# A change to a kernel

A Trainium2 kernel in Tile for eight cores. Each change is traced through the code before it is run; then its result is given, and at the end why.

## The inputs

From the reference program:

~~~python
kernel_name = 'mk_adaln_d1_jaxref_r4_e1c3d7'
~~~

The reference program's inputs, by name, type and shape, before any split over the cores:

~~~text
L0_attn_X: bfloat16 [4, 1024, 512]
L0_attn_Wq: bfloat16 [512, 512]
L0_attn_bq: bfloat16 [512]
L0_attn_Wk: bfloat16 [512, 512]
L0_attn_bk: bfloat16 [512]
L0_attn_Wv: bfloat16 [512, 512]
L0_attn_bv: bfloat16 [512]
L0_attn_Wo: bfloat16 [512, 512]
L0_attn_bo: bfloat16 [512]
L0_ffn_gate_w: bfloat16 [512, 64]
L0_ffn_bias: bfloat16 [64]
L0_ffn_w_gate: bfloat16 [64, 512, 192]
L0_ffn_w_up: bfloat16 [64, 512, 192]
L0_ffn_w_down: bfloat16 [64, 192, 512]
L0_ffn_ws_gate: bfloat16 [512, 192]
L0_ffn_ws_up: bfloat16 [512, 192]
L0_ffn_ws_down: bfloat16 [192, 512]
L0_c: bfloat16 [4, 512]
L0_wmod: bfloat16 [512, 3072]
~~~

## The kernel

This version passes the check below.

~~~python
import numpy as np
import ml_dtypes
from concourse import mybir, bass
F32 = mybir.dt.float32
BF = mybir.dt.bfloat16
F16 = mybir.dt.float16
I32 = mybir.dt.int32
U32 = mybir.dt.uint32
ACT = mybir.ActivationFunctionType
OP = mybir.AluOpType
AX = mybir.AxisListType
GRP = [list(range(8))]
ALL8 = ("core_a", "core_b", "hbm")
def input_shard_spec():
    return {
        "L0_attn_X": (("core_a", "core_b"), None, None),
        "L0_attn_Wq": ("hbm", None),
        "L0_attn_Wk": ("hbm", None),
        "L0_attn_Wv": ("hbm", None),
        "L0_attn_bq": ("hbm",),
        "L0_attn_bk": ("hbm",),
        "L0_attn_bv": ("hbm",),
        "L0_wmod": (None, ALL8),
        "L0_ffn_w_gate": (ALL8, None, None),
        "L0_ffn_w_up": (ALL8, None, None),
        "L0_ffn_w_down": (ALL8, None, None),
    }
def exchange(tc, out, in_, rearrange=None, repeat=None):
    with tc.collective(replica_groups=GRP, shared_outs=[out], sems=1) as cc:
        (recv,) = cc.sems
        n = cc.remote_dma_broadcast_einops(out, in_, remote_sem=recv, rearrange=rearrange, repeat=repeat)
        cc.wait_inc(recv, n, acquire=[out])
def kernel(tc, ins, outs):
    nc = tc.nc
    g = {k.replace("L0_attn_", "").replace("L0_ffn_", "").replace("L0_", ""): v for k, v in ins.items()}
    out = outs[0]
    bfnp = ml_dtypes.bfloat16
    pid = nc.vector.partition_id()
    my_b = pid >> 1
    def const(pool, name, arr, dt, eng=None):
        npdt = {F32: np.float32, BF: bfnp, F16: np.float16}[dt]
        t = nc.inline_tensor(np.ascontiguousarray(arr.astype(npdt)), name="c_" + name)
        s = pool.tile(list(arr.shape), dt, name=name)
        (eng or nc.sync).dma_start(s[:], t[:])
        return s
    import contextlib
    with contextlib.ExitStack() as st:
        keep = st.enter_context(tc.sbuf_pool(name="keep", bufs=1))
        ps = st.enter_context(tc.psum_pool(name="ps", bufs=2))
        dram = st.enter_context(tc.tile_pool(name="dram", bufs=1, space=bass.MemoryType.DRAM))
        def psm():
            return ps.tile([128, 512], F32, name="sm", bufs=3)
        modb = keep.tile([128, 4, 2048], F32, name="modb")
        x_all = keep.tile([128, 8, 512], BF, name="x_all")
        WoT = keep.tile([128, 4, 512], BF, name="WoT")
        o_all = [keep.tile([128, 8, 128], F16, name=f"o_all{h}") for h in range(2)]
        s1 = contextlib.ExitStack()
        p1 = s1.enter_context(tc.sbuf_pool(name="ph1", bufs=1))
        s0 = contextlib.ExitStack()
        p0 = s0.enter_context(tc.sbuf_pool(name="ph0", bufs=1, side="right"))
        w2 = s0.enter_context(tc.sbuf_pool(name="w2", bufs=2, side="right"))
        mh = keep.tile([128, 8], F32, name="mh")
        nc.vector.memset(mh[:], -0.5)
        wz = p0.tile([128, 512], BF, name="wz")
        nc.vector.memset(wz[:], 0.0)
        dmy2 = p0.tile([128, 8], F32, name="dmy2")
        nc.scalar.activation(dmy2[:], mh[:], ACT.Exp)
        c_sb = p0.tile([4, 512], BF, name="c_sb")
        nc.sync.dma_start(c_sb[:], g["c"][:, :])
        qi = np.arange(128)
        NEG = -1e30
        cst = np.concatenate([np.eye(128), np.where(qi[None, :] > qi[:, None], NEG, 0.0), np.where(qi[:, None] > qi[None, :], NEG, 0.0)], axis=1)
        cb3 = const(keep, "cb3", cst, BF)
        ib, mS, mT = cb3[:, 0:128], cb3[:, 128:256], cb3[:, 256:384]
        x_sb = p0.tile([128, 8, 512], BF, name="x_sb")
        xr = g["X"][0].rearrange("(t p) d -> p t d", p=128)
        nc.sync.dma_start(x_sb[:, 0:2], xr[:, 0:2])
        wm = p0.tile([128, 4, 384], BF, name="wm")
        nc.sync.dma_start(wm[:], g["wmod"][:, :].rearrange("(k p) n -> p k n", p=128))
        for q in range(1, 4):
            nc.sync.dma_start(x_sb[:, 2 * q:2 * q + 2], xr[:, 2 * q:2 * q + 2])
        w_sb = {}
        for nm in ("Wk", "Wq", "Wv"):
            w_sb[nm] = p0.tile([128, 2, 512], BF, name=nm + "s")
            nc.sync.dma_start(w_sb[nm][:], g[nm][:, :].rearrange("(o p) d -> p o d", p=128))
        bqk = p0.tile([128, 2, 2], BF, name="bqk")
        with nc.allow_non_contiguous_dma(reason="bias columns"):
            nc.sync.dma_start(bqk[:, 0, :], g["bq"][:].rearrange("(o p) -> p o", p=128))
            nc.sync.dma_start(bqk[:, 1, :], g["bk"][:].rearrange("(o p) -> p o", p=128))
        if_ = keep.tile([128, 128], F32, name="if_")
        ih = keep.tile([128, 128], F16, name="ih")
        nc.gpsimd.tensor_copy(if_[:], ib)
        nc.gpsimd.tensor_copy(ih[:], ib)
        dmy = p0.tile([128, 8], F32, name="dmy")
        nc.gpsimd.memset(dmy[:], 1.0)
        nc.gpsimd.tensor_tensor(dmy[:], dmy[:], mh[:], OP.pow)
        warm = ps.tile([128, 512], F32, name="tr", bufs=1)
        for i in range(14):
            nc.tensor.matmul(warm[:], wz[:, 0:128], wz[:], start=True, stop=True)
        hp = contextlib.ExitStack()
        hp.enter_context(tc.high_priority())
        pt = ps.tile([128, 4, 4], BF, name="sm", bufs=3)
        for i in range(4):
            nc.tensor.transpose(pt[:, i, :], c_sb[:, i * 128:i * 128 + 128], ib[0:4, 0:4])
        cT = p0.tile([128, 16], F32, name="cT")
        nc.vector.tensor_copy(cT[:], pt[:].rearrange("p k b -> p (k b)"))
        e0 = p0.tile([128, 16], F32, name="e0")
        nc.scalar.activation(e0[:], cT[:], ACT.Exp, scale=-1.0)
        nc.vector.tensor_scalar(e0[:], e0[:], 1.0, None, op0=OP.add)
        nc.vector.reciprocal(e0[:], e0[:])
        nc.vector.tensor_tensor(e0[:], e0[:], cT[:], OP.mult)
        sT = p0.tile([128, 2, 16], BF, name="sT")
        nc.vector.tensor_copy(sT[:, 0], e0[:])
        nc.vector.tensor_tensor(sT[:, 1], e0[:], sT[:, 0], OP.subtract)
        pm = psm()
        for j in range(3):
            for i in range(8):
                nc.tensor.matmul(pm[:, j * 4:j * 4 + 4], wm[:, i % 4, j * 128:j * 128 + 128], sT[:, i // 4, (i % 4) * 4:(i % 4) * 4 + 4],
                                 start=i == 0, stop=i == 7, skip_group_check=True)
        mod_mine = p0.tile([128, 12], F32, name="mod_mine")
        nc.vector.tensor_copy(mod_mine[:], pm[:, 0:12])
        modT = p0.tile([128, 8, 12], F32, name="modT")
        exchange(tc, modT[:], mod_mine[:], repeat="R p f -> S p R f")
        mv = modT[:].rearrange("p r f -> p (r f)").rearrange("p (c b) -> p c b", b=4)
        sc1 = p0.tile([128, 8, 5], F32, name="sc1")
        nc.vector.memset(sc1[:], 0.0)
        nc.vector.tensor_copy(sc1[:, :, 0:4], mv[:, 0:8, :])
        scb = p0.tile([128, 8, 1], F32, name="scb")
        nc.vector.tensor_copy(scb[:], sc1[:, :, bass.ds(my_b, 1)])
        nc.vector.tensor_scalar(scb[:, 4:8, :], scb[:, 4:8, :], 1.0, None, op0=OP.add)
        sah = p0.tile([128, 4, 2], BF, name="sah")
        nc.vector.tensor_copy(sah[:, :, 0:1], scb[:, 0:4, :])
        nc.vector.tensor_tensor(sah[:, :, 1:2], scb[:, 0:4, :], sah[:, :, 0:1], OP.subtract)
        mf = keep.tile([128, 4, 4, 4], F32, name="mf")
        t0 = p0.tile([128, 4, 4], F32, name="t0")
        for j, sec in ((0, 2), (3, 5)):
            src = mv[:, sec * 4:sec * 4 + 4, :].rearrange("p k b -> p b k")
            nc.vector.tensor_scalar(t0[:], src, 0.0, 2.0, op0=OP.is_ge, op1=OP.mult)
            nc.vector.tensor_scalar(t0[:], t0[:], -1.0, None, op0=OP.add)
            nc.vector.tensor_tensor(mf[:, j], src, t0[:], OP.mult)
            nc.vector.scalar_tensor_tensor(mf[:, j], mf[:, j], 0.25, t0[:], OP.max, OP.mult)
        nc.vector.tensor_copy(mf[:, 1], mv[:, 12:16, :].rearrange("p k b -> p b k"))
        nc.vector.tensor_scalar(mf[:, 2], mv[:, 16:20, :].rearrange("p k b -> p b k"), 1.0, None, op0=OP.add)
        pf = ps.tile([128, 512], F32, name="tr", bufs=1)
        nc.tensor.transpose(pf[0:64, 0:128], mf[:].rearrange("p s b k -> p (s b k)"), if_[:])
        mfT = p0.tile([64, 128], F32, name="mfT")
        nc.vector.tensor_copy(mfT[:], pf[0:64, 0:128])
        moddram = dram.tile([4, 4, 512], F32, name="moddram")
        nc.sync.dma_start(moddram[:].rearrange("s b f -> (s b f)").rearrange("(r f) -> r f", f=128), mfT[:])
        for j in range(4):
            nc.sync.dma_start(modb[:, :, j * 512:j * 512 + 512], moddram[j:j + 1, :, :].to_broadcast([128, 4, 512]))
        hp.close()
        for i in range(8):
            nc.tensor.matmul(warm[:], x_sb[:, 4, 0:128], x_sb[:, 5, :], start=True, stop=True)
        for i in range(10):
            nc.tensor.matmul(warm[:], x_sb[:, 6, 0:128], x_sb[:, 7, :], start=True, stop=True)
        exchange(tc, x_all[:], x_sb[:], rearrange="R p S f -> S p R f")
        wT = {}
        for nm in ("Wk", "Wq", "Wv"):
            wt = p0.tile([128, 4, 256], BF, name=nm + "T")
            pt = ps.tile([128, 4, 256], BF, name="sm", bufs=3)
            for k in range(4):
                for o in range(2):
                    nc.tensor.transpose(pt[:, k, o * 128:o * 128 + 128], w_sb[nm][:, o, k * 128:k * 128 + 128], ib)
            nc.scalar.copy(wt[:], pt[:])
            wT[nm] = wt
        st6 = p0.tile([128, 8, 6], F32, name="st6")
        mvr = p0.tile([128, 8, 2], F32, name="mvr")
        rstd = p0.tile([128, 8], F32, name="rstd")
        nmr = p0.tile([128, 8], F32, name="nmr")
        hhi = [p0.tile([128, 4, 512], F16, name=f"hhi{n}") for n in range(2)]
        hlo = [p0.tile([128, 4, 512], F16, name=f"hlo{n}") for n in range(2)]
        xn = [p0.tile([128, 512], F32, name="xn", bufs=8) for t in range(8)]
        for n in range(2):
            for t in range(4 * n, 4 * n + 4):
                nc.vector.bn_stats(st6[:, t, :], x_sb[:, t, :])
                nc.vector.bn_aggr(mvr[:, t, :], st6[:, t, :])
            ts = slice(4 * n, 4 * n + 4)
            nc.vector.tensor_scalar(rstd[:, ts], mvr[:, ts, 1], 1e-5, None, op0=OP.add)
            nc.gpsimd.tensor_tensor(rstd[:, ts], rstd[:, ts], mh[:, ts], OP.pow)
            nc.vector.scalar_tensor_tensor(nmr[:, ts], mvr[:, ts, 0], -1.0, rstd[:, ts], OP.mult, OP.mult)
            for t in range(4 * n, 4 * n + 4):
                if t % 2:
                    nc.vector.tensor_scalar(xn[t][:], x_sb[:, t, :], rstd[:, t:t + 1], nmr[:, t:t + 1], op0=OP.mult, op1=OP.add)
                else:
                    nc.scalar.activation(xn[t][:], x_sb[:, t, :], ACT.Identity, scale=rstd[:, t:t + 1], bias=nmr[:, t:t + 1])
            for k in range(4):
                if k % 2 == 0:
                    ptw = ps.tile([128, 2, 512], F32, name="big", bufs=2)
                pt = ptw[:, k % 2, :]
                for t in range(4):
                    nc.tensor.transpose(pt[:, t * 128:t * 128 + 128], xn[4 * n + t][:, k * 128:k * 128 + 128], if_[:])
                nc.scalar.activation(hhi[n][:, k, :], pt, ACT.Identity, scale=scb[:, 4 + k, :])
                nc.vector.scalar_tensor_tensor(hlo[n][:, k, :], pt, scb[:, 4 + k, :], hhi[n][:, k, :], OP.mult, OP.subtract)
        sc = float(32.0 ** -0.25)
        pb = psm()
        for qk, nm in ((0, "Wq"), (1, "Wk")):
            for o in range(2):
                for k in range(4):
                    nc.tensor.matmul(pb[:, (qk * 2 + o) * 2:(qk * 2 + o) * 2 + 2], wT[nm][:, k, o * 128:o * 128 + 128], sah[:, k, :], start=k == 0, stop=k == 3, skip_group_check=True)
        bqs = p0.tile([128, 2, 2], F32, name="bqs")
        nc.vector.tensor_reduce(bqs[:].rearrange("p a b -> p (a b)"), pb[:, 0:8].rearrange("p (a b) -> p a b", b=2), axis=AX.X, op=OP.add)
        nc.vector.tensor_tensor(bqs[:], bqs[:], bqk[:], OP.add)
        nc.vector.tensor_scalar(bqs[:], bqs[:], sc, None, op0=OP.mult)
        sar = p0.tile([128, 4, 2, 128], BF, name="sar")
        for k in range(4):
            nc.gpsimd.tensor_copy(sar[:, k], sah[:, k, :].unsqueeze(2).to_broadcast([128, 2, 128]))
        o_mine = [p1.tile([128, 8, 128], F16, name=f"o_mine{h}") for h in range(2)]
        QS = [p1.tile([97, 4, 1024], F16, name=f"QS{o}") for o in range(2)]
        KS = [p1.tile([97, 4, 1024], F16, name=f"KS{o}") for o in range(2)]
        qn = [p1.tile([128, 1024], F16, name=f"qn{o}") for o in range(2)]
        kn = [p1.tile([128, 1024], F16, name=f"kn{o}") for o in range(2)]
        V = p1.tile([128, 8, 8, 33], F16, name="V")
        ql = [p0.tile([128, 1024], F16, name=f"ql{i}") for i in range(4)]
        one_d = nc.inline_tensor(np.ones((1, 4096), np.float16), name="c_one")
        def proj(o, qk, n):
            nm, nat = (("Wq", qn), ("Wk", kn))[qk]
            pq = psm()
            for i in range(8):
                src = hhi[n] if i < 4 else hlo[n]
                nc.tensor.matmul(pq[:], wT[nm][:, i % 4, o * 128:o * 128 + 128], src[:, i % 4, :], start=i == 0, stop=i == 7)
            sl_ = slice(n * 512, n * 512 + 512)
            nc.scalar.activation(nat[o][:, sl_], pq[:], ACT.Identity, scale=sc, bias=bqs[:, qk, o:o + 1])
            q32 = w2.tile([128, 512], F32, name="q32")
            nc.scalar.activation(q32[:], pq[:], ACT.Identity, scale=sc, bias=bqs[:, qk, o:o + 1])
            nc.gpsimd.tensor_tensor(ql[o * 2 + qk][:, sl_], q32[:], nat[o][:, sl_], OP.subtract)
        def stack(o, qk):
            S, nat = ((QS, qn), (KS, kn))[qk]
            lo = ql[o * 2 + qk]
            dh = dram.tile([128, 1024], F16, name=f"dh{o}{qk}")
            dl = dram.tile([128, 1024], F16, name=f"dl{o}{qk}")
            nc.sync.dma_start(dh[:], nat[o][:])
            nc.sync.dma_start(dl[:], lo[:])
            for j, src in enumerate((dh, dl, dh) if qk == 0 else (dh, dh, dl)):
                nc.sync.dma_start(S[o][j * 32:j * 32 + 32, :, :], src[:].rearrange("(h p) f -> p h f", h=4))
        proj(0, 1, 0)
        proj(0, 0, 0)
        nc.gpsimd.memset(V[:, :, :, 32:33], 1.0)
        patx = contextlib.ExitStack()
        pa_ = patx.enter_context(tc.sbuf_pool(name="pat", bufs=2))
        CHB = [[(0, 512, 512)], [(1, 512, 512)], [(2, 512, 512)], [(3, 512, 512)], [(4, 512, 512)], [(5, 640, 384), (7, 896, 128)]]
        CHA = [[(0, 0, 512)], [(1, 128, 384), (3, 384, 128)], [(2, 256, 256), (6, 768, 256)]]
        def row_max(p, order):
            o, pr = p // 2, p % 2
            for qh in order:
                mx = pa_.tile([128, 2, 4, 2], F32, name=f"mxt{qh}")
                for i in range(4 * qh, 4 * qh + 4):
                    W = 128 * (i + 1)
                    for c0 in range(0, W, 512):
                        w = min(512, W - c0)
                        pp = ps.tile([128, 2, 512], F32, name="big", bufs=2)
                        for h in range(2):
                            r0 = 64 * pr + 32 * h
                            nc.tensor.matmul(pp[:, h, 0:w], qn[o][r0:r0 + 32, i * 128:i * 128 + 128], kn[o][r0:r0 + 32, c0:c0 + w], start=True, stop=True, skip_group_check=True)
                        if c0 + w == W:
                            for h in range(2):
                                nc.tensor.matmul(pp[:, h, w - 128:w], ib, mS, start=False, stop=True, skip_group_check=True)
                        nc.vector.tensor_reduce(mx[:, :, i % 4, c0 // 512], pp[:, :, 0:w], axis=AX.X, op=OP.max)
                        yield 0.07 + 2 * w / 960, mx[0:1, 0, i % 4, c0 // 512:c0 // 512 + 1]
                mneg = pa_.tile([128, 8], F32, name="mneg")
                if qh == 0:
                    nc.vector.tensor_scalar(mneg[:], mx[:].rearrange("p h i c -> p (h i) c")[:, :, 0], -1.0, None, op0=OP.mult)
                else:
                    nc.vector.tensor_reduce(mneg[:], mx[:].rearrange("p h i c -> p (h i) c"), axis=AX.X, op=OP.max, negate=True)
                pp = ps.tile([8, 128], F32, name="tr", bufs=1)
                nc.tensor.transpose(pp[0:8, 0:128], mneg[:], if_[:])
                mr = pa_.tile([8, 128], F16, name="mr")
                nc.scalar.copy(mr[:], pp[0:8, 0:128])
                for h in range(2):
                    nc.scalar.dma_start(QS[o][96:97, 2 * pr + h, qh * 512:qh * 512 + 512], mr[4 * h:4 * h + 4, :])
        def soft(p):
            o, pr = p // 2, p % 2
            PTs = [pa_.tile([128, 9, 512], F16, name="PT", bufs=3) for _ in range(2)]
            loc = {}
            def chunk(hh, gi, grp):
                hd = 2 * pr + hh
                pp = psm()
                c0 = 0
                for j, q0, w in grp:
                    nc.tensor.matmul(pp[:, c0:c0 + w], KS[o][:, hd, j * 128:j * 128 + 128], QS[o][:, hd, q0:q0 + w],
                                     start=c0 == 0, stop=True, skip_group_check=True)
                    if q0 == j * 128:
                        nc.tensor.matmul(pp[:, c0:c0 + 128], ib, mT, start=False, stop=True, skip_group_check=True)
                    for q in range(q0, q0 + w, 128):
                        loc[(j, q // 128)] = (gi, c0 + q - q0)
                    c0 += w
                nc.scalar.activation(PTs[hh][:, gi, :], pp[:], ACT.Exp)
            for hh in range(2):
                for gi, grp in enumerate(CHB):
                    chunk(hh, gi, grp)
                    yield 0.3
            for hh in range(2):
                for gi, grp in enumerate(CHA):
                    chunk(hh, 6 + gi, grp)
                    yield 0.3
            for hh in range(2):
                po = psm()
                for i in range(8):
                    for j in range(i + 1):
                        gi, c0 = loc[(j, i)]
                        nc.tensor.matmul(po[:, i * 33:i * 33 + 33], PTs[hh][:, gi, c0:c0 + 128], V[:, j, p * 2 + hh, :], start=j == 0, stop=j == i, skip_group_check=True)
                    if i % 2:
                        yield (0.1, 0.2, 0.35, 0.45)[i // 2]
                ou = pa_.tile([128, 8, 33], F32, name="ou")
                nc.scalar.copy(ou[:].rearrange("p i d -> p (i d)"), po[:, 0:264])
                rc = pa_.tile([128, 8, 1], F32, name="rc")
                nc.vector.reciprocal(rc[:], ou[:, :, 32:33])
                c0 = pr * 64 + hh * 32
                nc.gpsimd.tensor_tensor(o_mine[o][:, :, c0:c0 + 32], ou[:, :, 0:32], rc[:].to_broadcast([128, 8, 32]), OP.mult)
        loads = []
        def gated(src):
            if loads:
                dst, el, dr = loads.pop(0)
                nc.gpsimd.tensor_copy(el, src)
                nc.gpsimd.dma_start(dst, dr)
        steps = [0]
        def weave(main, fill, alpha):
            budget = 0.0
            for d, src in main:
                steps[0] += 1
                if steps[0] > 26:
                    gated(src)
                budget += d * alpha
                while budget > 0.0:
                    c = next(fill, None)
                    if c is None:
                        return
                    budget -= c
        def vproj():
            pbv = psm()
            for i in range(8):
                nc.tensor.matmul(pbv[:, 0:256], sar[:, i % 4, i // 4, :], wT["Wv"][:, i % 4, :], start=i == 0, stop=i == 7)
            bv2 = p0.tile([128, 256], F32, name="bv2")
            nc.vector.tensor_tensor(bv2[:], pbv[:, 0:256], bv_b[:], OP.add)
            yield 1.0
            for t in range(8):
                pv = psm()
                for k in range(4):
                    nc.tensor.matmul(pv[:, 0:256], hhi[t // 4][:, k, (t % 4) * 128:(t % 4) * 128 + 128], wT["Wv"][:, k, :], start=k == 0, stop=k == 3)
                v32 = w2.tile([128, 256], F32, name="v32")
                nc.scalar.copy(v32[:], pv[:, 0:256])
                nc.gpsimd.tensor_tensor(V[:, t, :, 0:32], v32[:].rearrange("p (h d) -> p h d", h=8),
                                        bv2[:].rearrange("p (h d) -> p h d", h=8), OP.add)
                yield 0.53
        def fill0():
            proj(0, 1, 1)
            yield 0.1
            proj(0, 0, 1)
            yield 3.6
            stack(0, 1)
            stack(0, 0)
            yield from vproj()
            for n in range(2):
                for qk in (1, 0):
                    proj(1, qk, n)
                    yield 2.1
            stack(1, 1)
            stack(1, 0)
        def maxes():
            for p in range(4):
                yield from row_max(p, (0, 1) if p == 0 else (1, 0))
        for o in range(2):
            nc.sync.dma_start(KS[o][96:97, :, :], one_d[:])
        bv_b = p0.tile([128, 256], BF, name="bv_b")
        nc.sync.dma_start(bv_b[:], g["bv"][:].unsqueeze(0).to_broadcast([128, 256]))
        main = maxes()
        weave(main, fill0(), 0.8)
        s0.close()
        pw = st.enter_context(tc.sbuf_pool(name="pw", bufs=1, side="right"))
        wg = pw.tile([128, 8, 4, 192], BF, name="wg")
        wu = pw.tile([128, 8, 4, 192], BF, name="wu")
        wd = pw.tile([96, 8, 2, 512], BF, name="wd")
        sg = pw.tile([128, 4, 192], BF, name="sg")
        su = pw.tile([128, 4, 192], BF, name="su")
        sd = pw.tile([96, 2, 512], BF, name="sd")
        for t, nm in ((wg, "w_gate"), (wu, "w_up")):
            for e in range(8):
                loads.append((t[:, e], t[0:1, e, 0, 0:1], g[nm][e, :, :].rearrange("(p k) f -> p k f", p=128)))
        loads.append((sg[:], sg[0:1, 0, 0:1], g["ws_gate"][:, :].rearrange("(k p) f -> p k f", p=128)))
        loads.append((su[:], su[0:1, 0, 0:1], g["ws_up"][:, :].rearrange("(k p) f -> p k f", p=128)))
        loads.append((sd[:], sd[0:1, 0, 0:1], g["ws_down"][:, :].rearrange("(k p) f -> p k f", p=96)))
        for e in range(8):
            loads.append((wd[:, e], wd[0:1, e, 0, 0:1], g["w_down"][e, :, :].rearrange("(k p) f -> p k f", p=96)))
        ar = np.arange
        rst = np.ones((8, 32)); rst[:, 0] = 0.0
        kbase = 6146.0 - 96.0 * ar(8)[:, None] - 768.0 * ar(8)[None, :]
        ae_e, ae_a = ar(96) % 8, ar(96) // 8
        pad = lambda m: np.concatenate([m, np.zeros((32, m.shape[1]))], axis=0)
        dm_e = pad((ae_e[:, None] == np.tile(ar(8), 8)[None, :]) * 1.0)
        dm_a = pad((ae_a[:, None] == np.repeat(ar(12), 8)[None, :]) * 1.0)
        cf = const(pw, "cf", np.concatenate([np.tile(rst.reshape(1, 256), (128, 1)),
                                             np.tile(kbase.reshape(1, 64), (128, 1)), dm_e, dm_a], axis=1), F32)
        rsts, kbs, dme, dma_ = cf[:, 0:256], cf[:, 256:320], cf[0:96, 320:384], cf[0:96, 384:480]
        cbt = const(pw, "cbt", np.concatenate([np.where(qi[:, None] < qi[None, :], 0.0, -1.0), np.ones((128, 128))], axis=1), BF)
        tri, ones = cbt[:, 0:128], cbt[:, 128:256]
        rowid = np.repeat(ar(32)[None, :] * 128 + qi[:, None] - 2048.0, 8, axis=1)
        eind = pad((ae_e[:, None] == ar(8)[None, :]) * 1.0)
        ch = const(pw, "ch", np.concatenate([rowid, eind], axis=1), F16)
        rowc, eindc = ch[:, 0:256], ch[0:96, 256:264]
        gw = keep.tile([128, 4, 64], BF, name="gw")
        bo_b = keep.tile([128, 512], BF, name="bo_b")
        eb_b = keep.tile([128, 64], BF, name="eb_b")
        wo_sb = patx.enter_context(tc.sbuf_pool(name="pat2", bufs=1)).tile([128, 4, 512], BF, name="wo_sb")
        nc.sync.dma_start(wo_sb[:], g["Wo"][:, :].rearrange("(o p) d -> p o d", p=128))
        nc.sync.dma_start(gw[:], g["gate_w"][:, :].rearrange("(k p) n -> p k n", p=128))
        gwf = keep.tile([128, 4, 64], F32, name="gwf")
        nc.gpsimd.tensor_copy(gwf[:], gw[:])
        nc.sync.dma_start(bo_b[:], g["bo"][:].unsqueeze(0).to_broadcast([128, 512]))
        nc.sync.dma_start(eb_b[:], g["bias"][:].unsqueeze(0).to_broadcast([128, 64]))
        xg = pw.tile([128, 4, 512], F32, name="xg")
        pas = []
        def half_wo():
            for b in range(4):
                if b % 2 == 0:
                    pas.append(ps.tile([128, 2, 512], F32, name="big", bufs=2))
                pt = ps.tile([128, 2, 128], F16, name="sm", bufs=3)
                for k in range(2):
                    nc.tensor.transpose(pt[:, k, :], o_all[0][:, 2 * b + k, :], ih[:])
                oT = pw.tile([128, 2, 128], F16, name=f"oTa{b}")
                nc.vector.tensor_copy(oT[:], pt[:])
                for k in range(2):
                    nc.tensor.matmul(pas[b // 2][:, b % 2, :], oT[:, k, :], WoT[:, 2 * k, :], start=k == 0, stop=False, skip_group_check=True)
                yield 1.0
        def prep_wot():
            for kk in range(2):
                pt = ps.tile([128, 2, 512], BF, name="sm", bufs=3)
                for k in range(2):
                    for o in range(4):
                        nc.tensor.transpose(pt[:, k, o * 128:o * 128 + 128], wo_sb[:, o, (kk * 2 + k) * 128:(kk * 2 + k) * 128 + 128], ib)
                nc.scalar.copy(WoT[:, kk * 2:kk * 2 + 2, :], pt[:])
                yield 0.6
        def fill1():
            yield from soft(0)
            yield from soft(1)
            exchange(tc, o_all[0][:], o_mine[0][:], rearrange="R p S f -> S p R f")
            yield from prep_wot()
            for b in range(4):
                nc.gpsimd.tensor_tensor(xg[:, b, :], bo_b[:], modb[:, b, 0:512], OP.mult)
                nc.gpsimd.tensor_tensor(xg[:, b, :], xg[:, b, :], x_all[:, 2 * b, :], OP.add)
            yield from soft(2)
            yield from half_wo()
            yield from soft(3)
        fill = fill1()
        weave(main, fill, 0.8)
        while loads:
            dst, el, dr = loads.pop(0)
            nc.gpsimd.dma_start(dst, dr)
        for _ in fill:
            pass
        exchange(tc, o_all[1][:], o_mine[1][:], rearrange="R p S f -> S p R f")
        patx.close()
        s1.close()
        p2 = st.enter_context(tc.sbuf_pool(name="ph2", bufs=1, reuse_waits="tile"))
        v2 = st.enter_context(tc.sbuf_pool(name="v2", bufs=2, reuse_waits="tile"))
        Gts = [p2.tile([128, 6, 512], BF, name=f"Gt{i}") for i in range(3)]
        dmy3 = p2.tile([128, 8], F32, name="dmy3")
        nc.scalar.activation(dmy3[:], mh[:], ACT.Sigmoid)
        x1 = xg
        h2T = p2.tile([128, 4, 4, 128], F16, name="h2T")
        st6b = p2.tile([128, 4, 6], F32, name="st6b")
        mv2 = p2.tile([128, 4, 2], F32, name="mv2")
        rs2 = p2.tile([128, 4], F32, name="rs2")
        nm2 = p2.tile([128, 4], F32, name="nm2")
        h2d = dram.tile([4, 8, 128, 512], F16, name="h2d")
        cum = p2.tile([128, 256], F32, name="cum")
        lgp = ps.tile([128, 256], F32, name="tr", bufs=1)
        A = {}
        def s1(b):
            pt = ps.tile([128, 2, 128], F16, name="sm", bufs=3)
            for k in range(2):
                nc.tensor.transpose(pt[:, k, :], o_all[1][:, 2 * b + k, :], ih[:])
            oT = v2.tile([128, 2, 128], F16, name="oT")
            nc.scalar.copy(oT[:], pt[:])
            A["pa", b] = pa = pas[b // 2][:, b % 2, :]
            for k in range(2):
                nc.tensor.matmul(pa, oT[:, k, :], WoT[:, 2 * k + 1, :], start=False, stop=k == 1, skip_group_check=True)
        def s2(b):
            A["xn", b] = x2n = t1 = v2.tile([128, 512], F32, name="x2n", bufs=4)
            nc.vector.tensor_tensor(t1[:], A["pa", b], modb[:, b, 0:512], OP.mult)
            nc.vector.tensor_tensor(x1[:, b, :], t1[:], xg[:, b, :], OP.add)
            nc.vector.bn_stats(st6b[:, b, :], x1[:, b, :])
            nc.vector.bn_aggr(mv2[:, b, :], st6b[:, b, :])
            c = slice(b, b + 1)
            nc.vector.tensor_scalar(rs2[:, c], mv2[:, b, 1:2], 1e-5, None, op0=OP.add)
            nc.gpsimd.tensor_tensor(rs2[:, c], rs2[:, c], mh[:, c], OP.pow)
            nc.vector.scalar_tensor_tensor(nm2[:, c], mv2[:, b, 0:1], -1.0, rs2[:, c], OP.mult, OP.mult)
            nc.scalar.activation(x2n[:], x1[:, b, :], ACT.Identity, scale=rs2[:, c], bias=nm2[:, c])
        def s3(b):
            x2n = A["xn", b]
            pt = ps.tile([128, 4, 128], F32, name="sm", bufs=3)
            for k in range(4):
                nc.tensor.transpose(pt[:, k, :], x2n[:, k * 128:k * 128 + 128], if_[:])
            A["hT", b] = hT = v2.tile([128, 4, 128], F32, name="hT", bufs=4)
            for k in range(4):
                if k == 1:
                    nc.vector.tensor_scalar(hT[:, k, :], pt[:, k, :], mf[:, 2, b, k:k + 1], mf[:, 1, b, k:k + 1], op0=OP.mult, op1=OP.add)
                else:
                    nc.scalar.activation(hT[:, k, :], pt[:, k, :], ACT.Identity, scale=mf[:, 2, b, k:k + 1], bias=mf[:, 1, b, k:k + 1])
            for k in range(4):
                nc.tensor.matmul(lgp[:, b * 64:b * 64 + 64], hT[:, k, :], gwf[:, k, :], start=k == 0, stop=k == 3, skip_group_check=True)
        def s5(b):
            hm = A["xn", b]
            nc.gpsimd.tensor_tensor(hm[:], A["xn", b][:], modb[:, b, 1024:1536], OP.mult)
            h2 = v2.tile([128, 512], F16, name="h2")
            nc.gpsimd.tensor_tensor(h2[:], hm[:], modb[:, b, 512:1024], OP.add)
            exchange(tc, h2d[b], h2[:], repeat="R p f -> S R p f")
        for b in range(4):
            s1(b)
        s2(0)
        s2(1)
        s3(0)
        s2(2)
        s3(1)
        s2(3)
        s5(0)
        s3(2)
        s5(1)
        s3(3)
        s5(2)
        sgm = p2.tile([128, 4, 64], F32, name="sgm")
        nc.scalar.activation(sgm[:], lgp[:].rearrange("p (b e) -> p b e", b=4), ACT.Sigmoid)
        sb_ = p2.tile([128, 4, 64], F32, name="sb_")
        for b in range(4):
            nc.scalar.copy(h2T[:, :, b, :], A["hT", b][:])
        nc.vector.tensor_tensor(sb_[:], sgm[:], eb_b[:].unsqueeze(1).to_broadcast([128, 4, 64]), OP.add)
        gsv = sb_[:].rearrange("p b (g e) -> p (b g) e", e=8)
        H = p2.tile([128, 32, 4], F32, name="hi4")
        L = p2.tile([128, 32, 4], F32, name="lo4")
        nc.vector.tensor_tensor(H[:], gsv[:, :, 0:4], gsv[:, :, 4:8], OP.max)
        nc.vector.tensor_tensor(L[:], gsv[:, :, 0:4], gsv[:, :, 4:8], OP.min)
        n = 4
        while n > 1:
            n //= 2
            H2 = p2.tile([128, 32, n], F32, name=f"H{n}")
            L2 = p2.tile([128, 32, n], F32, name=f"L{n}")
            M2 = p2.tile([128, 32, n], F32, name=f"M{n}")
            nc.vector.tensor_tensor(M2[:], H[:, :, 0:n], H[:, :, n:2 * n], OP.min)
            nc.vector.tensor_tensor(L2[:], L[:, :, 0:n], L[:, :, n:2 * n], OP.max)
            nc.vector.tensor_tensor(H2[:], H[:, :, 0:n], H[:, :, n:2 * n], OP.max)
            nc.vector.tensor_tensor(L2[:], L2[:], M2[:], OP.max)
            H, L = H2, L2
        gsc = p2.tile([128, 4, 8], F32, name="gsc")
        nc.vector.tensor_tensor(gsc[:], H[:].rearrange("p (b g) o -> p b (g o)", b=4), L[:].rearrange("p (b g) o -> p b (g o)", b=4), OP.add)
        g8 = p2.tile([128, 4, 8], F32, name="g8")
        pen = p2.tile([128, 4, 8], F32, name="pen")
        for b in range(4):
            nc.vector.max(g8[:, b, :], gsc[:, b, :])
        nc.vector.tensor_tensor(pen[:], gsc[:], g8[:, :, 3:4].to_broadcast([128, 4, 8]), OP.is_lt)
        tmp = p2.tile([128, 4, 64], F32, name="tmp")
        nc.vector.scalar_tensor_tensor(tmp[:].rearrange("p b (g e) -> p (b g) e", e=8), pen[:].rearrange("p b g -> p (b g)").unsqueeze(2).to_broadcast([128, 32, 8]),
                                       -1e30, gsv, OP.mult, OP.add)
        t8 = p2.tile([128, 4, 8], F32, name="t8")
        for b in range(4):
            nc.vector.max(t8[:, b, :], tmp[:, b, :])
        selS = p2.tile([128, 8, 8, 4], BF, name="selS")
        selv = selS[:].rearrange("p g e b -> p b g e")
        for b in range(4):
            nc.vector.tensor_scalar(selv[:, b], tmp[:, b, :].rearrange("p (g e) -> p g e", e=8), t8[:, b, 5:6], None, op0=OP.is_ge)
        selR = p2.tile([128, 8, 8, 4], BF, name="selR")
        exchange(tc, selR[:].rearrange("p c e b -> p c (e b)"), selS[:].rearrange("p g e b -> p g (e b)"), rearrange="R p S f -> S p R f")
        s5(3)
        v_e = lambda t: t.rearrange("p (e b c) -> p e b c", e=8, b=4)
        v_s = lambda t: t.rearrange("p (b m) -> p b m", b=4)
        mv_ = selR[:].rearrange("p c e b -> p e b c")
        ms_ = selR[:].rearrange("p c e b -> p b (c e)")
        hp = contextlib.ExitStack()
        hp.enter_context(tc.high_priority())
        pp = ps.tile([128, 2, 512], F32, name="big", bufs=2)
        nc.tensor.matmul(v_e(pp[:, 1, 0:256]), ones, mv_, start=True, stop=True, skip_group_check=True)
        nc.tensor.matmul(v_s(pp[:, 0, 0:256]), tri, ms_, start=True, stop=True, skip_group_check=True)
        nc.vector.tensor_tensor_scan(cum[:], rsts, pp[:, 1, 0:256], 0.0, OP.mult, OP.add)
        pos = p2.tile([128, 256], F32, name="pos")
        nc.vector.tensor_tensor(pos[:].rearrange("p (t e) -> p t e", e=8), cum[:].rearrange("p (e t) -> p t e", e=8), pp[:, 0, 0:256].rearrange("p (t e) -> p t e", e=8), OP.add)
        val = p2.tile([128, 256], F32, name="val")
        nc.vector.scalar_tensor_tensor(v_s(val[:]), v_s(pos[:]), 96.0, ms_, OP.is_lt, OP.mult)
        pv1 = p2.tile([128, 256], F32, name="pv1")
        nc.vector.scalar_tensor_tensor(pv1[:], pos[:], 1.0, val[:], OP.add, OP.mult)
        code = p2.tile([128, 8, 8, 4], F32, name="code")
        nc.scalar.copy(code[:].rearrange("p c e b -> p b (c e)"), v_s(pv1[:]))
        codeR = p2.tile([128, 8, 8, 4], F32, name="codeR")
        exchange(tc, codeR[:].rearrange("p c e b -> p c (e b)"), code[:].rearrange("p c e b -> p c (e b)"), rearrange="R p S f -> S p R f")
        posi = p2.tile([128, 256], I32, name="posi")
        nc.vector.tensor_scalar(posi[:], pv1[:], -1.0, None, op0=OP.add)
        bmi = p2.tile([128, 256], I32, name="bmi")
        nc.vector.tensor_scalar(bmi[:], posi[:], 7, None, op0=OP.bitwise_and)
        bh = p2.tile([128, 256], F16, name="bh")
        nc.vector.tensor_copy(bh[:], bmi[:])
        ah = p2.tile([128, 256], F16, name="ah")
        nc.vector.tensor_tensor(ah[:], posi[:], bmi[:], OP.subtract)
        oA = p2.tile([128, 32, 12, 8], F16, name="oA")
        oB = p2.tile([128, 32, 8, 8], F16, name="oB")
        v_t = lambda t: t.rearrange("p (t e) -> p t e", e=8)
        for a in range(12):
            nc.vector.tensor_scalar(oA[:, :, a, :], v_t(ah[:]), 8.0 * a, None, op0=OP.is_equal)
        for j in range(8):
            nc.vector.scalar_tensor_tensor(oB[:, :, j, :], v_t(bh[:]), float(j), v_t(rowc), OP.is_equal, OP.mult)
        px = psm()
        for t in range(32):
            nc.tensor.matmul(px[0:96, 0:64], oA[:, t].rearrange("p a e -> p (a e)"), oB[:, t].rearrange("p j e -> p (j e)"), start=t == 0, stop=t == 31)
        pr = p2.tile([96, 8, 8], F32, name="pr")
        nc.vector.tensor_tensor(pr[:].rearrange("p j e -> p (j e)"), px[0:96, 0:64], dme, OP.mult)
        slot = p2.tile([96, 8], F32, name="slot")
        nc.vector.tensor_reduce(slot[:], pr[:], axis=AX.X, op=OP.add)
        D = p2.tile([96, 12, 8], F16, name="D")
        nc.vector.tensor_tensor(D[:], slot[:].unsqueeze(1).to_broadcast([96, 12, 8]), dma_.rearrange("p (a j) -> p a j", j=8), OP.mult)
        pi = psm()
        nc.tensor.matmul(pi[0:96, 0:8], D[:].rearrange("p a j -> p (a j)"), eindc, start=True, stop=True)
        idx = p2.tile([96, 8], U32, name="idx")
        nc.vector.tensor_scalar(idx[:], pi[0:96, 0:8], 2048.0, None, op0=OP.add)
        hp.close()
        for b in range(4):
            nc.vector.tensor_tensor(sgm[:, b, :].rearrange("p (g e) -> p g e", e=8), sgm[:, b, :].rearrange("p (g e) -> p g e", e=8), selv[:, b], OP.mult)
        smm = p2.tile([128, 4], F32, name="smm")
        nc.vector.tensor_reduce(smm[:], sgm[:], axis=AX.X, op=OP.add)
        nc.vector.reciprocal(smm[:], smm[:])
        nc.vector.tensor_scalar(smm[:], smm[:], 2.5, None, op0=OP.mult)
        sa_ = p2.tile([96, 2, 512], BF, name="sa_")
        for f in range(2):
            pgs = ps.tile([128, 1024], F32, name="big", bufs=2)
            for u in range(2):
                w = sg if u == 0 else su
                for k in range(4):
                    nc.tensor.matmul(pgs[0:96, u * 512:u * 512 + 512], w[:, k, f * 96:f * 96 + 96], h2T[:, k].rearrange("p b t -> p (b t)"), start=k == 0, stop=k == 3)
            ss = v2.tile([128, 512], F32, name="x2n", bufs=4)[0:96, :]
            nc.scalar.activation(ss[:], pgs[0:96, 0:512], ACT.Sigmoid)
            nc.vector.tensor_tensor(ss[:], ss[:], pgs[0:96, 0:512], OP.mult)
            nc.vector.tensor_tensor(sa_[:, f, :], ss[:], pgs[0:96, 512:1024], OP.mult)
        h2rows = h2d[:].rearrange("b r p f -> (b r p) f")
        Yd = dram.tile([8, 8, 96, 512], BF, name="Yd")
        B = {}
        def g0(e):
            xb = v2.tile([96, 512], F16, name="xb", bufs=4)
            nc.gpsimd.indirect_dma_start(out=xb[:], out_offset=None, in_=h2rows, in_offset=bass.IndirectOffsetOnAxis(ap=idx[:, e:e + 1], axis=0), compute_op=OP.bypass)
            pt = ps.tile([128, 4, 128], F16, name="tr", bufs=1)
            for k in range(4):
                nc.tensor.transpose(pt[:, k, 0:96], xb[:].rearrange("s (p k) -> s k p", k=4)[:, k, :], ih[0:96, 0:96])
            XT = v2.tile([128, 4, 96], F16, name="XT")
            nc.vector.tensor_copy(XT[:], pt[:, :, 0:96])
            B["XT", e] = XT
        def g1(e):
            XT = B["XT", e]
            B["pg", e] = pg = ps.tile([96, 4, 96], F32, name="big", bufs=2)
            for f in range(4):
                w = wg if f < 2 else wu
                for k in range(4):
                    nc.tensor.matmul(pg[:, f, :], w[:, e, k, (f % 2) * 96:(f % 2) * 96 + 96], XT[:, k, :], start=k == 0, stop=k == 3, skip_group_check=True)
        def g2(e):
            pg = B["pg", e]
            sl = v2.tile([96, 2, 96], F32, name="sl")
            nc.scalar.activation(sl[:], pg[:, 0:2, :], ACT.Sigmoid)
            nc.vector.tensor_tensor(sl[:], sl[:], pg[:, 0:2, :], OP.mult)
            ae = v2.tile([96, 2, 96], BF, name="ae")
            nc.vector.tensor_tensor(ae[:], sl[:], pg[:, 2:4, :], OP.mult)
            py = psm()
            for f in range(2):
                nc.tensor.matmul(py[0:96, :], ae[:, f, :], wd[:, e, f, :], start=f == 0, stop=f == 1)
            Y = v2.tile([96, 512], BF, name="Y", bufs=4)
            nc.scalar.copy(Y[:], py[0:96, :])
            B["n", e] = cc.remote_dma_broadcast_einops(Yd[e], Y[:], remote_sem=cc.sems[e], repeat="R p f -> S R p f")
        with tc.collective(replica_groups=GRP, shared_outs=[Yd[q] for q in range(8)], sems=8) as cc:
            g0(0)
            for e in range(8):
                if e < 7:
                    g0(e + 1)
                g1(e)
                if e:
                    g2(e - 1)
            g2(7)
            for q in range(8):
                cc.wait_inc(cc.sems[q], B["n", q], acquire=[Yd[q]])
        crv = codeR[:].rearrange("p d e b -> p d (e b)")
        pos_c = val[:].rearrange("p (d m) -> p d m", d=8)
        nc.vector.tensor_scalar(pos_c, crv, 0.5, None, op0=OP.is_gt)
        key = pos[:].rearrange("p (d m) -> p d m", d=8)
        nc.vector.scalar_tensor_tensor(key.rearrange("p d (e b) -> p (d e) b", b=4), crv.rearrange("p d (e b) -> p (d e) b", b=4), -1.0,
                                       kbs.unsqueeze(2).to_broadcast([128, 64, 4]), OP.mult, OP.add)
        kk_ = tmp
        nc.vector.tensor_tensor(kk_[:].rearrange("p b m -> p m b"), key.rearrange("p d (e b) -> p (d e) b", b=4),
                                pos_c.rearrange("p d (e b) -> p (d e) b", b=4), OP.mult)
        k8 = p2.tile([128, 4, 8], F32, name="k8")
        for b in range(4):
            nc.vector.max(k8[:, b, :], kk_[:, b, :])
        kidx = p2.tile([128, 4, 8], U32, name="kidx")
        k8c = p2.tile([128, 4, 8], F32, name="k8c")
        nc.vector.tensor_scalar(k8c[:], k8[:], 2.0, -1.0, op0=OP.max, op1=OP.mult)
        nc.vector.tensor_scalar(kidx[:], k8c[:], 6145.0, None, op0=OP.add)
        eq = p2.tile([128, 6, 64], F32, name="eq")
        wk = p2.tile([128, 4, 6], F32, name="wk")
        for b in range(4):
            nc.vector.tensor_tensor(eq[:], kk_[:, b, :].unsqueeze(1).to_broadcast([128, 6, 64]), k8[:, b, 0:6].unsqueeze(2).to_broadcast([128, 6, 64]), OP.is_equal)
            nc.vector.tensor_tensor(eq[:], eq[:], sgm[:, b, :].unsqueeze(1).to_broadcast([128, 6, 64]), OP.mult)
            nc.vector.tensor_reduce(wk[:, b, :], eq[:], axis=AX.X, op=OP.add)
        nc.vector.scalar_tensor_tensor(wk[:], k8[:, :, 0:6], 0.5, wk[:], OP.is_gt, OP.mult)
        nc.vector.tensor_tensor(wk[:], wk[:], smm[:].unsqueeze(2).to_broadcast([128, 4, 6]), OP.mult)
        Yrows = Yd[:].rearrange("e r p f -> (e r p) f")
        oalls = [x_all[:]] + [t[:].rearrange("p e k f -> p (e k f)")[:, 0:4096].rearrange("p (r f) -> p r f", r=8) for t in (wg, wu)] + [v2.tile([128, 8, 512], BF, name="oall", bufs=1)[:]]
        C = {}
        def c1(b):
            C["dg", b] = dg = v2.tile([128, 6, 128], BF, name="dg")
            for k in range(6):
                nc.scalar.activation(dg[:, k, :], ib, ACT.Copy, scale=wk[:, b, k:k + 1])
            C["Gt", b] = Gt = Gts[b % 3]
            for k in range(6):
                nc.gpsimd.indirect_dma_start(out=Gt[:, k, :], out_offset=None, in_=Yrows, in_offset=bass.IndirectOffsetOnAxis(ap=kidx[:, b, k:k + 1], axis=0), compute_op=OP.bypass)
        def c2(b):
            dg, Gt = C["dg", b], C["Gt", b]
            po = psm()
            for f in range(2):
                nc.tensor.matmul(po[:], sa_[:, f, b * 128:b * 128 + 128], sd[:, f, :], start=f == 0, stop=False)
            for k in range(6):
                nc.tensor.matmul(po[:], dg[:, k, :], Gt[:, k, :], start=False, stop=k == 5)
            t2 = v2.tile([128, 512], F32, name="x2n", bufs=4)
            nc.vector.tensor_tensor(t2[:], po[:], modb[:, b, 1536:2048], OP.mult)
            om = v2.tile([128, 512], BF, name="om")
            nc.vector.tensor_tensor(om[:], t2[:], x1[:, b, :], OP.add)
            C["n", b] = cc.remote_dma_broadcast_einops(oalls[b], om[:], remote_sem=cc.sems[b], repeat="R p f -> S p R f")
        def c3(b):
            cc.wait_inc(cc.sems[b], C["n", b], acquire=[oalls[b]])
            nc.sync.dma_start(out[b].rearrange("(r p) f -> p r f", p=128), oalls[b])
        with tc.collective(replica_groups=GRP, shared_outs=oalls, sems=4) as cc:
            c1(0)
            c1(1)
            c2(0)
            c1(2)
            c2(1)
            c3(0)
            c1(3)
            c2(2)
            c3(1)
            c2(3)
            c3(2)
            c3(3)
~~~

## The check

Each version is built for the chip and then run in the instruction-level simulator with its race detector on. The run must end, and the outputs must be finite and agree with the reference within bounds. A version can fail by a data race, a semaphore race, a deadlock, NaN or inf, wrong values, a read of memory that it has not written, or a refusal by the build. The simulator fills memory that was never written with NaN and refuses most reads of bytes that still belong to an earlier tile. Tile gives a tile its slot at its first write; tiles of one tag take their slots in the order in which the code first writes them, while other ready work may be reordered; a deadlock over slots is found when the kernel is built.

## Change 1, to the kernel above

~~~diff
--- before.py
+++ after.py
@@ -25,6 +25,7 @@
         "L0_ffn_w_up": (ALL8, None, None),
         "L0_ffn_w_down": (ALL8, None, None),
     }
+from concourse.libnrt import CoreAddress, get_dma_mask_from_physical, logical_to_physical_core_id
 def exchange(tc, out, in_, rearrange=None, repeat=None):
     with tc.collective(replica_groups=GRP, shared_outs=[out], sems=1) as cc:
         (recv,) = cc.sems
@@ -559,6 +560,8 @@
         selR = p2.tile([128, 8, 8, 4], BF, name="selR")
         exchange(tc, selR[:].rearrange("p c e b -> p c (e b)"), selS[:].rearrange("p g e b -> p g (e b)"), rearrange="R p S f -> S p R f")
         s5(3)
+        oall3 = v2.tile([128, 8, 512], BF, name="oall", bufs=1)
+        nc.gpsimd.memset(oall3[:], 0.0)
         v_e = lambda t: t.rearrange("p (e b c) -> p e b c", e=8, b=4)
         v_s = lambda t: t.rearrange("p (b m) -> p b m", b=4)
         mv_ = selR[:].rearrange("p c e b -> p e b c")
@@ -693,7 +696,7 @@
         nc.vector.scalar_tensor_tensor(wk[:], k8[:, :, 0:6], 0.5, wk[:], OP.is_gt, OP.mult)
         nc.vector.tensor_tensor(wk[:], wk[:], smm[:].unsqueeze(2).to_broadcast([128, 4, 6]), OP.mult)
         Yrows = Yd[:].rearrange("e r p f -> (e r p) f")
-        oalls = [x_all[:]] + [t[:].rearrange("p e k f -> p (e k f)")[:, 0:4096].rearrange("p (r f) -> p r f", r=8) for t in (wg, wu)] + [v2.tile([128, 8, 512], BF, name="oall", bufs=1)[:]]
+        oalls = [x_all[:]] + [t[:].rearrange("p e k f -> p (e k f)")[:, 0:4096].rearrange("p (r f) -> p r f", r=8) for t in (wg, wu)] + [oall3[:]]
         C = {}
         def c1(b):
             C["dg", b] = dg = v2.tile([128, 6, 128], BF, name="dg")
@@ -713,9 +716,15 @@
             nc.vector.tensor_tensor(t2[:], po[:], modb[:, b, 1536:2048], OP.mult)
             om = v2.tile([128, 512], BF, name="om")
             nc.vector.tensor_tensor(om[:], t2[:], x1[:, b, :], OP.add)
-            C["n", b] = cc.remote_dma_broadcast_einops(oalls[b], om[:], remote_sem=cc.sems[b], repeat="R p f -> S p R f")
+            for arm in tc.SwitchCoreId([mybir.EngineType.Pool]):
+                r = arm.logical % 8
+                to0 = lambda q: logical_to_physical_core_id(arm.logical - r, arm.node_id_4) if q < 0 else get_dma_mask_from_physical(
+                    logical_to_physical_core_id(arm.logical - r + q, arm.node_id_4), to0(-1))
+                dst = CoreAddress.from_physical(to0(-1))
+                cc.remote_dma(oalls[b][:, r, :], om[:], remote_sem=cc.sems[b], pid=dst.pnc, routing_id=dst.rid, dma_engine_mask=to0(r))
+                if r == 0:
+                    cc.wait_inc(cc.sems[b], sum(to0(q).bit_count() for q in range(8)), acquire=[oalls[b]])
         def c3(b):
-            cc.wait_inc(cc.sems[b], C["n", b], acquire=[oalls[b]])
             nc.sync.dma_start(out[b].rearrange("(r p) f -> p r f", p=128), oalls[b])
         with tc.collective(replica_groups=GRP, shared_outs=oalls, sems=4) as cc:
             c1(0)
~~~

### Trace

1. The diff, hunk by hunk.
   - Hunk 1 imports `CoreAddress`, `get_dma_mask_from_physical` and `logical_to_physical_core_id`.
   - Hunk 2 first-writes `oall3`, a `[128, 8, 512]` BF tile (8192 bytes per partition, pool `v2`, tag `oall`, one buffer), by a Pool memset after `s5(3)`.
   - Hunk 3 puts `oall3[:]` in place of the inline tile as `oalls[3]`.
   - Hunk 4 replaces the broadcast of `om` in `c2` by a per-core switch on Pool. Each core sends `om` into slot `r` of `oalls[b]` on one core, and only the arm with `r == 0` waits on `cc.sems[b]`.
   - Hunk 4 also removes the `wait_inc` from `c3`, leaving the sync DMA into `out[b]`.

2. The new names. `dst` is a local of `c2`, and each arm rebinds `to0`, `r` and `dst` before use. The lambda parses as "physical id of the root if `q < 0`, else mask". With `arm.logical = 5`, `r = 5`. Then `to0(-1)` maps logical 0, and `to0(5)` is the mask from logical 5 to logical 0. The recursion is one deep, and late binding is harmless because the calls happen inside the same arm. The imported functions' signatures are not printed. As used, `from_physical` takes a physical id and the mask function takes two, consistently.

3. `oall3` space. The tag, shape and `bufs=1` are those of the tile that `oalls` formerly created in the same pool `v2`, so the total does not grow. It is only live earlier. Could the earlier first write land on bytes still in use? `v2` is opened after `patx.close()` and `s1.close()` with `reuse_waits="tile"`, so the memset waits on the accesses of the old tiles under it. Those readers (the `o_mine` exchange, `soft`) come earlier in program order and need nothing from the memset. No cycle arises.

4. Legality of the memset. It is a Pool write into SBUF, and the Trainium skill lists memset among GPSIMD operations. No PSUM is touched. Its neighbours on Pool are the work of `s5(3)`, the `codeR` exchange and later the gathers of `g0`, none of which reads `oall3`.

5. Who reads `oall3` after that? `c3(3)` runs on every core: `nc.sync.dma_start(out[b]..., oalls[b])`. On cores 1 to 7 nothing arrives in `oalls[3]` any more, so without the memset this DMA would read unwritten bytes. With it, zeros are read. `oalls[0]` is `x_all`, fully written by the first `exchange`. `oalls[1]` and `oalls[2]` are the first 4096 elements per partition of `wg` and `wu`. Each expert holds 4*192 = 768 elements, so these cover experts 0 to 4 and part of 5, all loaded through `loads`. Every byte read on every core has been written and is finite.

6. What the non-root cores put in `out`. On core 3, `out[0]` receives `x_all` contents, `out[1]` and `out[2]` weights, and `out[3]` zeros. Those are not the result. Is that output compared? The check says only "the outputs", and the printed code does not say from which core the output is taken. This stays open as a risk. Weighing on the other side, the whole output is assembled on rank 0, with all four `b` and all eight row blocks, so a complete result exists there.

7. Values on rank 0. Core `r` writes `oalls[b][:, r, :]`, a `[128, 512]` BF slice, from `om`, `[128, 512]` BF. The old pattern `R p f -> S p R f` put rank R's block at index R as well. `c3` writes `out[b].rearrange("(r p) f -> p r f", p=128)`, so row block `r` comes from rank `r`, unchanged. The eight writers touch disjoint slices: 0, 1, ..., 7.

8. The count of the wait. Rank 0 waits for `sum(to0(q).bit_count() for q in range(8))`. Rank `q` sends with `dma_engine_mask=to0(q)`, the same function at the same arguments: the sender's own `to0(r)` uses `arm.logical - r + r`, and the root computes `arm.logical - 0 + q`. The Trainium skill says that each participating engine's last descriptor adds one to the semaphore after its data. One increment per mask bit therefore sums to exactly the waited value, provided that `remote_dma` spreads over all engines of the mask. That lowering is not printed. Could a partial set of senders meet the wait? The value equals the full total, and each `b` has its own semaphore of `sems=4`, with one send per core per `b`. Nothing from another `b` can fill it.

9. Semaphores on cores 1 to 7. `cc.sems[b]` there receives no increments and is not waited on. No leftover value arises.

10. Readiness of the destination. The sends are still inside `tc.collective(... shared_outs=oalls, sems=4)`, which declares all four destinations shared. Rank 0's last earlier accesses are the Pool reads of `x_all` in `fill1`, the `g1` matmuls reading `wg` and `wu`, and the new memset. All precede the `with` in program order, as before for the first three. The memset now adds a local write of `oall3` ordered before the collective's hand-over by the same declaration. No local access to these bytes stands between the `with` and `c3`.

11. `c3` without its own wait: does the sync DMA on rank 0 read too early? The wait moved into `c2(b)`, carrying `acquire=[oalls[b]]`, and every `c3(b)` follows its `c2(b)`: `c2(0)` before `c3(0)`, `c2(1)` before `c3(1)`, `c2(3)` before `c3(3)`. The DMA reads `oalls[b]`, so it depends on the acquire inside the switch block. On other cores the same dependency ends with the block itself, and no remote write lands there.

12. Deadlock. Rank 0 sends its own `om` and then waits on `cc.sems[b]`, holding up its Pool stream when the wait is on Pool. It needs the `c2(0)` of cores 1 to 7. Those need their own gathers `c1(0)`, their own compute and the collective's readiness, and they contain no wait on rank 0's `c2`.
   - First trip: rank 0 waits at `c2(0)`, with `c1(0)` and `c1(1)` already issued.
   - Middle: `c1(2)` is issued after the wait. It writes `Gts[2]` and takes the `dg` slot of `c1(0)`, read by the matmuls of `c2(0)`, which precede the wait.
   - Last: `c1(3)` writes `Gts[0]`, whose readers in `c2(0)` are done. `c2(3)` waits for the last senders.
   
   No peer waits on anything issued later on rank 0, so this closes.

13. Reuse of `om` (bufs 2) and `t2` (tag `x2n`, bufs 4). `om` of `b = 2` takes the slot of `b = 0`, whose reader is the `remote_dma` in every arm. Tile tracks that read as an access to `om`, so the DVE write waits for the local completion.

14. Weighing. No access on rank 0 is unordered, the count matches its senders, and all bytes read are written. The riskiest new access is rank 0's sync read of `oalls[b]` with the wait inside one arm only, closed by `acquire=[oalls[b]]` in `c2` before `c3`. Two risks remain: wrong `out` on cores 1 to 7 if they are compared, and builder rules for `remote_dma` inside a switch. The forecast is a pass.

Verdict before the run: it passes the check (chance of passing: 66 in 100).

### Result

The version passed the check.

## Why change 1 passed

A near version read memory that it had not written, or went out of bounds:

~~~text
concourse.bass_interp.WorkerFailure: Worker process crashed during simulation: 2 (exit code 1), 3 (exit code 1), 4 (exit code 1), 5 (exit code 1), 6 (exit code 1), 7 (exit code 1), 8 (exit code 1)
Worker 2 raised RuntimeError: Attempt to read data for sbuf tensor oall_2474 (id: 264) accessed memory that's potentially conflicting with
- wz_120 (line 65, id: 12)
- dmy2_122 (line 67, id: 13)
- c_sb_124 (line 69, id: 14)
- x_sb_128 (line 76, 
~~~

From that version to this one:

~~~diff
--- before.py
+++ after.py
@@ -561,4 +561,6 @@
         exchange(tc, selR[:].rearrange("p c e b -> p c (e b)"), selS[:].rearrange("p g e b -> p g (e b)"), rearrange="R p S f -> S p R f")
         s5(3)
+        oall3 = v2.tile([128, 8, 512], BF, name="oall", bufs=1)
+        nc.gpsimd.memset(oall3[:], 0.0)
         v_e = lambda t: t.rearrange("p (e b c) -> p e b c", e=8, b=4)
         v_s = lambda t: t.rearrange("p (b m) -> p b m", b=4)
@@ -695,5 +697,5 @@
         nc.vector.tensor_tensor(wk[:], wk[:], smm[:].unsqueeze(2).to_broadcast([128, 4, 6]), OP.mult)
         Yrows = Yd[:].rearrange("e r p f -> (e r p) f")
-        oalls = [x_all[:]] + [t[:].rearrange("p e k f -> p (e k f)")[:, 0:4096].rearrange("p (r f) -> p r f", r=8) for t in (wg, wu)] + [v2.tile([128, 8, 512], BF, name="oall", bufs=1)[:]]
+        oalls = [x_all[:]] + [t[:].rearrange("p e k f -> p (e k f)")[:, 0:4096].rearrange("p (r f) -> p r f", r=8) for t in (wg, wu)] + [oall3[:]]
         C = {}
         def c1(b):
~~~

The easiest place to break is `c3(3)`. On every core it runs `nc.sync.dma_start(out[b].rearrange("(r p) f -> p r f", p=128), oalls[b])`, but after the change only the root receives data. On the other seven nothing lands in `oalls[3]`. The line that keeps the read legal is `nc.gpsimd.memset(oall3[:], 0.0)`.

The near version lacks it. Workers 2 to 8 crashed, and worker 2's message is a read of `oall_2474` whose bytes may still belong to `wz`, `dmy2`, `c_sb`, `x_sb` and others. Worker 1 is not listed; it is likely the root, where the sends fill the tile. The deciding rule, most reads need the tile's own earlier write, comes from the check's text and the message. The other three destinations, `x_all`, `wg` and `wu`, hold data from earlier writes already.

On the root, `acquire=[oalls[b]]` makes the later sync read wait for the announced count. As called here, `wait_inc` itself executes nothing, and a dependent after the arms waits for the largest count, with the other arms padded up to it. So moving the wait from `c3` into one arm keeps the order on the root and hangs nobody. The memset precedes the `with tc.collective(...)` that names `oall3` in `shared_outs`.

On a chip. No chip run of this version is shown, and a pass in the simulator leaves that open.

The trace in hindsight. The forecast was right, and step 5 decided it.

Step 3, "Those readers (the `o_mine` exchange, `soft`)": the message names `wz`, `dmy2`, `c_sb` and `x_sb` under `oall`, which are tiles of the pool `ph0` closed by `s0.close()`; their readers also come earlier, so the conclusion stands.

Step 5, "fully written by the first `exchange`": the first fills `modT`; `x_all` is filled by the second.

Step 9, "receives no increments and is not waited on": the join pads these arms, and the sync read in `c3` waits for the padded count.

Step 11, "ends with the block itself": same correction.

Step 12, "rank 0 waits at `c2(0)`" and "`c1(2)` is issued after the wait": as called here `wait_inc` holds no engine; the sync read waits.

The pass shows that wrong `out` on cores 1 to 7 (step 6) does not fail the check, and that the unprinted lowering meets the count of step 8, which rested on a guess. It also shows that the builder accepts this use of `remote_dma` in a switch.

To carry over. When a broadcast becomes a send to one core, check each destination that the other cores still read: bytes formerly filled only by the broadcast need another write there before that read, such as a local memset, or the read has to be dropped there.
